# Session recommender: sparse graph propagation over items, attention, and item scores

A Trainium2 kernel in raw Bass, and a series of changes to it. Each change is traced through the code, then its result is given.

After sorting the edges into tiles by destination bucket, the kernel runs two propagation layers over the tiles in chunks of `T` = 24. GPSIMD gathers embedding rows into 48 `msg` slots, each counted on its own `s_g` semaphore. VectorE builds a scaled one-hot row block from the iota in `bank[7]`, TensorE multiplies the gathered rows by it into a PSUM bank, and VectorE adds that bank into `acc` at an offset loaded at run time. The semaphores `s_S`, `s_mm` and `s_acc` link the one-hot, the product and the add of each tile, while ScalarE's `fetch` refills the tile metadata and releases gathers through `s_mr`. After the layers, session rows are gathered from `combined`, weighted by attention, and multiplied with the normalised item table to give scores.

## The kernel

This version passes the check below. Parts that the changes do not touch are left out, as marked.

~~~python
from contextlib import ExitStack
import concourse.bass as bass
from concourse import mybir
ALU = mybir.AluOpType
ACT = mybir.ActivationFunctionType
AX_X = mybir.AxisListType.X
F32 = mybir.dt.float32
BF16 = mybir.dt.bfloat16
I32 = mybir.dt.int32
I16 = mybir.dt.int16
P = 128
W_K = 12.0
EPS = 1e-12
LAYERS = 2
def ge(eng, sem, value):
    if isinstance(value, int) and value <= 0:
        return
    eng.wait_ge(sem, value)
def recommender_program(nc, items, inputs, alias, features, adj_row, adj_col, adj_val, emb,
                        w_1, w_2, glu1_w, glu1_b, glu2_w, out):
    B, L = items.shape
    N, D = emb.shape
    E = adj_row.shape[0]
    BT = B // P
    BUCKET = 256
    NB = -(-N // BUCKET)
    ROWS = NB * BUCKET
    COLS = E // P
    TAIL = E - COLS * P
    C = 8
    CA = 6
    SG = 8
    GR = -(-(COLS + 1) // (C * SG))
    R = 4
    NK = -(-(SG * C * P + NB * (R - 1)) // (R * P))
    LC = NK * R
    GC = SG * C
    H = GC // 2
    SKIP = NK // 2 + 1
    RANK = 19
    BIG = float(2 ** 23)
    KEPT = 7
    LAST = -(-(COLS + 1 - (GR - 1) * GC) // C)
    NKL = -(-(LAST * C * P + NB * (R - 1)) // (R * P)) // 2 * 2 + 1
    LCL = NKL * R
    SKIPL = NKL // 2 + 1
    FIRST = (LC - LCL) // (2 * R)
    Q = 4
    ECOLS = (GR * SG + Q) * C
    assert GR % 2 == 1 and C == 8 and NB == 49 and 1 < LAST < SG and SG % Q == 0
    assert SG * C * P + NB * (R - 1) + SKIP * R <= (P - 1) * LC and LC == 2 * (SKIP * R - 2)
    assert LAST * C * P + NB * (R - 1) + SKIPL * R <= (P - 1) * LCL and LCL == 2 * (SKIPL * R - 2)
    assert (LC - LCL) % (2 * R) == 0 and NKL < NK
    T = 24
    NT = -(-((E + GR * NB * (R - 1) + NB * (P - 1)) // P) // T) * T
    NST = NT // T
    FAR = float(2 ** 20)
    SR, PR, LEAD = 8, 4, 4
    PACE, AHEAD = 8, 12
    OPEN, NORMS = 5, 8
    assert NT <= N and NST % 2 == 0 and SG % Q == 0 and D == P and 0 < TAIL < P and T % SR == 0 and SR % PR == 0 and LEAD <= PR
    LOOP = 2 * min(NST // 2 - 1, L // 2, NB // 2)
    LG = 4
    NG = -(-L // LG)
    NR = 4
    NS = -(-N // 512)
    REM = N - (NS - 1) * 512
    assert 2 * NG >= NS
    TC = [T * (NST * n // 3) for n in range(4)]
    FITS = "a tile's offset is 256 times the buckets that begin at or before it, less one: 0 to ROWS - 256"
    assert T % 4 == 0 and max(TC[n + 1] - TC[n] for n in range(3)) <= 512
    with ExitStack() as ctx:
        def sb(name, shape, dt=F32):
            return ctx.enter_context(nc.sbuf_tensor(name, shape, dt))
        def sem(name):
            return ctx.enter_context(nc.semaphore(name))
        slots = nc.dram_tensor("sorted_edges", [NT * P // R, 2 * R], F32).ap()
        table1 = nc.dram_tensor("table1", [ROWS, D], F32).ap()
        combined = nc.dram_tensor("combined", [ROWS, D], F32).ap()
        acc = sb("acc", [P, ROWS])
        big = sb("big", [P, ROWS])
        ring = sb("ring", [P, 2 * L * D])
        at = [0]
        def carve(base, words, dt=F32):
            v = base[:, at[0]:at[0] + words]
            at[0] += words
            return v if dt == F32 else v.bitcast(dt)
        e_row = carve(big, ECOLS, I32)
        e_col = carve(big, ECOLS, I32)
# ... lines 90 to 215 left out
        g1T = sb("g1T", [D, D])
        g2T = sb("g2T", [D, D])
        b1c = sb("b1c", [D, 1])
        erow = sb("erow", [L, D])
        eT = sb("eT", [D, L])
        posb = sb("posb", [D, L])
        bank = [ctx.enter_context(nc.psum_tensor(f"bank{i}", [P, 512], F32)) for i in range(8)]
        row_p = bank[0][:, 0:P]
        row_c = bank[1][:, 0:LC]
        def in_bank(bt, k, q):
            return bank[q + (2 * (k % 2) if bt == 0 else 0)]
        def octv(b):
            return bank[b][:, 0:NB * C].rearrange("p (b t) -> p b t", t=C)
        def group_bank(g):
            return bank[4 + 2 * (g % 2)]
        s_edge = sem("s_edge")
        s_sess = sem("s_sess")
        s_wts = sem("s_wts")
        s_cst = sem("s_cst")
# ... lines 235 to 265 left out
        s_mtc = sem("s_mtc")
        s_mta = sem("s_mta")
        s_meta = sem("s_meta")
        s_meta0 = sem("s_meta0")
        s_mr = sem("s_mr")
        s_mrdy = sem("s_mrdy")
        s_iota = sem("s_iota")
        s_g = [sem(f"s_g{u}") for u in range(2 * T)]
        s_S = sem("s_S")
        s_mm = sem("s_mm")
        s_acc = sem("s_acc")
        s_t1 = sem("s_t1")
        s_t1a = sem("s_t1a")
        s_t1v = sem("s_t1v")
        s_t1w = sem("s_t1w")
        s_eld = sem("s_eld")
        s_fld = sem("s_fld")
        s_fz = sem("s_fz")
        s_ec = sem("s_ec")
        s_eT = sem("s_eT")
        s_ea = sem("s_ea")
        s_t2 = sem("s_t2")
        s_g2r = sem("s_g2r")
# ... lines 289 to 301 left out
        s_sid = sem("s_sid")
        s_sq = s_g[0:2 * NG]
        s_x = sem("s_x")
        s_xc = sem("s_xc")
# ... lines 306 to 327 left out
        GRP = 7
# ... lines 329 to 384 left out
        def _(pool):
            pool.iota(iota_bc[:, :, :], [[1, NB], [0, GC]], base=0, channel_multiplier=0,
                      allow_small_or_imprecise_dtypes=True).then_inc(s_cst, 1)
            pool.memset(onesb[:, :], 1.0).then_inc(s_cst, 1)
            pool.memset(ones[:, :], 1.0).then_inc(s_cst, 1)
            pool.memset(ident[:, :], 0.0).then_inc(s_cst, 1)
            pool.wait_ge(s_cst, 4)
            pool.affine_select(out=ident[:, :], in_=ident[:, :], compare_op=ALU.not_equal, fill=1.0, base=0,
# ... lines 393 to 396 left out
            pool.iota(tile_iota[:, :], [[1, NT]], base=0, channel_multiplier=0,
                      allow_small_or_imprecise_dtypes=True).then_inc(s_cst, 1)
            pool.iota(iota_p[:, :], [[1, P]], base=0, channel_multiplier=0,
                      allow_small_or_imprecise_dtypes=True).then_inc(s_cst, 1)
            pool.iota(iota_c[:, :, :], [[1, LC], [0, C]], base=-(LC // 2), channel_multiplier=0,
                      allow_small_or_imprecise_dtypes=True).then_inc(s_cst, 1)
            pool.iota(block_at[:, :], [[R, NK], [LC, P]], base=-SKIP * R, channel_multiplier=0,
                      allow_small_or_imprecise_dtypes=True).then_inc(s_cst, 1)
            pool.iota(block_id[:, :], [[1, NK]], base=-SKIP, channel_multiplier=NK,
                      allow_small_or_imprecise_dtypes=True).then_inc(s_cst, 1)
            pool.iota(iota_r[:, :], [[1, BUCKET]], base=0, channel_multiplier=0,
                      allow_small_or_imprecise_dtypes=True).then_inc(s_cst, 1)
            pool.iota(iota_l[:, :], [[1, L]], base=0, channel_multiplier=0,
                      allow_small_or_imprecise_dtypes=True).then_inc(s_cst, 1)
            pool.wait_ge(s_cst, 11)
            pool.memset(block_id[0:1, 0:SKIP], FAR).then_inc(s_cst, 1)
            pool.iota(blank[:, :, 0:1], [[BUCKET, NT], [0, 1]], base=0, channel_multiplier=0,
                      allow_small_or_imprecise_dtypes=True).then_inc(s_blank, 1)
            pool.memset(blank[:, :, 1:2], 0.0).then_inc(s_blank, 1)
            def opened(n, waits):
                pool.wait_ge(s_gate, n + 1)
                for s, v in waits:
                    ge(pool, s, v)
                pool.tensor_tensor(gate[:, 0:1], gate[:, 1:2], gate[:, 1:2], ALU.add).then_inc(s_gate, 1)
            def scatter(g, h, blocks=NK, skip=0):
                opened(g, [(s_gev, g + 3), (s_to, g + 2)])
                for k in range(blocks):
                    pool.indirect_dma_start(slots, bass.IndirectOffsetOnAxis(block_to[:, h, k:k + 1], 0),
                                            moved[:, h, (skip + k) * R:(skip + k + 1) * R, :].rearrange("p r w -> p (r w)"), None,
                                            bounds_check=NT * P // R - 1, oob_is_err=False).then_inc(s_sct, 16)
                pool.wait_ge(s_free, g + 3)
                pool.wait_ge(s_sct, 16 * (NK * g + blocks))
                pool.tensor_tensor(gate[:, 2:3], gate[:, 1:2], gate[:, 1:2], ALU.add).then_inc(s_free, 1)
            pool.wait_ge(s_ls, 1)
            pool.iota(block_at_l[:, :], [[R, NKL], [LCL, P]], base=-SKIPL * R, channel_multiplier=0,
                      allow_small_or_imprecise_dtypes=True).then_inc(s_lat, 1)
            pool.iota(block_id_l[:, :], [[1, NKL]], base=-SKIPL, channel_multiplier=NKL,
                      allow_small_or_imprecise_dtypes=True).then_inc(s_lat, 1)
            pool.wait_ge(s_lat, 2)
            pool.memset(block_id_l[0:1, 0:SKIPL], FAR).then_inc(s_lat, 1)
            pool.sem_inc(s_free, 3)
            pool.wait_ge(s_zero, 16)
            with pool.Fori(0, GR // 2) as i:
                for h in range(2):
                    scatter(2 * i + h, h)
            scatter(GR - 1, 0, NKL, FIRST)
            def gather_step(layer, source, c, h):
                pool.wait_ge(s_mr, NST * layer + c + 1)
                for u in range(T):
                    s = h * T + u
                    if u % PACE == 0:
                        ge(pool, s_mm, NT * layer + T * c + u - AHEAD)
                    pool.indirect_dma_start(msg[:, s, :], None, source,
                                            bass.IndirectOffsetOnAxis(cring[:, s:s + 1], 0)).then_inc(s_g[s], 16)
            for layer, source in enumerate((emb, table1)):
                if layer:
                    pool.wait_ge(s_t1w, 16 * (NB // GRP))
                for c in range(NST):
                    gather_step(layer, source, c, c % 2)
            pool.wait_ge(s_cw, 16 * (NB // GRP))
            pool.wait_ge(s_sid, 1)
            for bt in range(BT):
                half = bt % 2
                for l in range(L):
                    if l % LG == 0:
                        k = l // LG
                        if bt == 0:
                            ge(pool, s_gnT, min(NB, NORMS * (k - OPEN)))
                        else:
                            ge(pool, s_x, NG * bt + k - OPEN)
                        if bt >= 2:
                            pool.wait_ge(s_wd, L * (bt - 2) + min(L, LG * (k + 1)))
                    pool.indirect_dma_start(seq[:, half, l, :], None, combined,
                                            bass.IndirectOffsetOnAxis(sidi[:, l, bt:bt + 1], 0)
                                            ).then_inc(s_sq[half * NG + l // LG], 16)
        @block.scalar
        def _(act):
# ... lines 474 to 493 left out
            def evacuate(g, h):
                act.wait_ge(s_free, g + 2)
                act.copy(moved[:, h, :, :].rearrange("p c w -> p w c"),
                         group_bank(h)[:, 0:2 * LC].rearrange("p (w c) -> p w c", w=2)).then_inc(s_gev, 1)
            def payloads(g, s, h):
# ... lines 499 to 502 left out
                for t in range(CA):
                    if s == 1 and t == C // 4:
                        act.wait_ge(s_pm, SG * g + Q)
                        evacuate(g - 1, 1 - h)
                    for q, what in enumerate((code, e_val)):
                        last = act.activation(at_c[:, r, t, q, :], hot_c[:, r, :, t], ACT.Copy,
                                              scale=what[:, bass.ds(n * C + t, 1)])
                    last.then_inc(s_val, 1)
            with act.Fori(0, GR // 2) as i:
                for h in range(2):
                    for s in range(SG):
                        payloads(2 * i + h, s, h)
            for s in range(LAST):
                payloads(GR - 1, s, 0)
            act.wait_ge(s_pm, SG * (GR - 1) + LAST + Q)
            evacuate(GR - 1, 0)
            def fetch(layer, c, h):
                ge(act, s_mm, NT * layer + T * (c - 1))
                act.copy(mlo[:, h * T:(h + 1) * T], m_lo[:, bass.ds(c * T, T)])
                act.copy(mval[:, h * T:(h + 1) * T], m_val[:, bass.ds(c * T, T)])
                act.copy(cring[:, h * T:(h + 1) * T], m_col[:, bass.ds(c * T, T)]).then_inc(s_mr, 1)
            act.wait_ge(s_to, GR + 1)
            act.activation(acc[:, :], ones[:, 0:1].broadcast_to([P, ROWS]), ACT.Copy, scale=0.0).then_inc(s_az, 1)
            act.copy(bank[7][:, 0:BUCKET], iota_r[:, :]).then_inc(s_iota, 1)
            for m in range(-(-NT // P)):
                w = min(P, NT - P * m)
                act.wait_ge(s_mtr, m + 1)
                act.copy(m_val[:, m * P:m * P + w], bank[2 + m % 2][:, 0:w]).then_inc(s_mta, 1)
# ... lines 531 to 536 left out
            fetch(0, 1, 1)
            with act.Fori(1, NST // 2) as i:
                for h in range(2):
                    fetch(0, 2 * i + h, h)
# ... lines 541 to 546 left out
            def emb_rows(c, h):
                act.wait_ge(s_eT, c + 1)
                act.copy(idle[:, h:h + 1], ones[:, 0:1])
                act.copy(gnr[:, h, :, :], big_rows[:, bass.ds(2 * c, 2), :]).then_inc(s_ec, 1)
            with act.Fori(0, LOOP // 2) as i:
                for h in range(2):
# ... lines 553 to 559 left out
            for g in range(NB):
                act.wait_ge(s_t2, g + 1)
                act.copy(acc[:, 2 * D * g:2 * D * (g + 1)], bank[g % 4][:, 0:2 * D]).then_inc(s_g2r, 1)
            act.wait_ge(s_g2r, NB)
            for g in range(0, NB, 2):
# ... lines 565 to 579 left out
            def tanh_step(bt, k):
                m, w = NG * bt + k, min(LG, L - LG * k)
                act.wait_ge(s_z, m + 1)
                ge(act, s_y, NG * (bt - 1) + k + 1)
                for j in range(w):
                    l = LG * k + j
                    last = act.activation(nh1[:, l * P:(l + 1) * P], in_bank(bt, k, 1)[:, j * P:(j + 1) * P],
                                          ACT.Tanh, bias=posb[:, L - 1 - l:L - l])
                last.then_inc(s_th, 1)
            def read_in(bt, k):
                if bt >= BT:
                    return
                m, w = NG * bt + k, min(LG, L - LG * k)
                if k < NG:
                    act.wait_ge(s_x, m + 1)
                    ge(act, s_z, m - 1)
                    act.copy(xT[:, m % 2, 0:w * P], in_bank(bt, k, 0)[:, 0:w * P]).then_inc(s_xc, 1)
                if k:
                    tanh_step(bt, k - 1)
# ... lines 599 to 619 left out
        def _(dve):
# ... lines 621 to 627 left out
            def link(ins):
                chain[0] += 1
                ins.then_inc(s_v, 1)
                dve.wait_ge(s_v, chain[0])
# ... lines 632 to 636 left out
            def hot_buckets(g):
                dve.tensor_tensor(hot_b[:, :, :], iota_bc[:, :, :],
                                  bkt[:, bass.ds(g * GC, GC)].unsqueeze(1).broadcast_to([P, NB, GC]),
                                  ALU.is_equal).then_inc(s_oh, 1)
            def count_group(g):
                dve.tensor_tensor(kept[:, g, :, :] if g < KEPT else tally[:, g % 2, :, :], iota_bc[:, :, :],
                                  bkt[:, g * GC:(g + 1) * GC].unsqueeze(1).broadcast_to([P, NB, GC]),
                                  ALU.is_equal).then_inc(s_oh1, 1)
# ... lines 645 to 692 left out
            def hot_columns(g, s, h):
                n, r = SG * g + s, s % Q
                dve.wait_ge(s_val, CA * n + CA)
                dve.tensor_tensor(hot_c[:, r, :, :], row_c.unsqueeze(2).broadcast_to([P, LC, C]),
                                  place_c[:, h, s * C:(s + 1) * C].unsqueeze(1).broadcast_to([P, LC, C]),
                                  ALU.is_equal).then_inc(s_hc, 1)
            def hot_partitions(g, s, h):
                n, r = SG * g + s, s % Q
                dve.wait_ge(s_pm, n + 1)
                dve.tensor_tensor(at_p[:, r, :, :], row_p.unsqueeze(1).broadcast_to([P, C, P]),
                                  place_p[:, h, s * C:(s + 1) * C].unsqueeze(2).broadcast_to([P, C, P]),
                                  ALU.is_equal).then_inc(s_hp, 1)
            def last_columns(g, s):
                n, r = SG * g + s, s % Q
                dve.wait_ge(s_hc, n + 1)
                dve.tensor_tensor(at_c[:, r, CA:C, :, :],
                                  hot_c[:, r, :, CA:C].rearrange("p n t -> p t n").unsqueeze(2).broadcast_to([P, C - CA, 2, LC]),
                                  pays[:, bass.ds(n * C + CA, C - CA), :].unsqueeze(3).broadcast_to([P, C - CA, 2, LC]),
                                  ALU.mult).then_inc(s_valv, 1)
            def edges_before(g):
                dve.wait_ge(s_pre, g + 1)
                dve.tensor_reduce(ahead[:, :], octv(5), AX_X, ALU.add).then_inc(s_rk, 1)
            def first_places(g):
                dve.wait_ge(s_rk, RANK * g + 1)
                dve.scalar_tensor_tensor(first[:, :], ahead[:, :], 1.0,
                                         lstart[:, bass.ds(g, 1), 0:NB].rearrange("p o b -> p (o b)"),
                                         ALU.add, ALU.add).then_inc(s_rk, 1)
            def first_rounded(g):
                dve.wait_ge(s_rk, RANK * g + 2)
                dve.tensor_scalar(round_1[:, :], first[:, :], 1.0 / P, BIG, ALU.mult, ALU.add).then_inc(s_rk, 1)
            def first_high(g):
                dve.wait_ge(s_rk, RANK * g + 3)
                dve.tensor_scalar(pairs[:, :, 0:1], round_1[:, :].unsqueeze(2), BIG, None, ALU.subtract).then_inc(s_rk, 1)
            def first_low(g):
                dve.wait_ge(s_rk, RANK * g + 4)
                dve.scalar_tensor_tensor(pairs[:, :, 1:2], pairs[:, :, 0:1], -float(P), first[:, :].unsqueeze(2),
                                         ALU.mult, ALU.add).then_inc(s_rk, 1)
            def pair_counts(g, hot):
                dve.tensor_tensor(pairs[:, :, 2:H + 2], hot[:, :, 0:H], hot[:, :, H:GC], ALU.add).then_inc(s_rk, 1)
            def lane_scan(g):
                dve.wait_ge(s_rk, RANK * g + 6)
                dve.tensor_tensor_scan(summed[:, :, :].rearrange("p b t -> p (b t)"),
                                       carry[:, :, :].rearrange("p b t -> p (b t)"),
                                       pairs[:, :, :].rearrange("p b t -> p (b t)"), 0.0, ALU.mult, ALU.add
                                       ).then_inc(s_rk, 1)
            def second_of_pair(g, hot):
                dve.wait_ge(s_rk, RANK * g + 7)
                dve.tensor_tensor(lane[:, :, H:GC], summed[:, :, 2:H + 2], hot[:, :, H:GC], ALU.mult).then_inc(s_rk, 1)
            def first_of_pair(g, hot):
                dve.tensor_tensor(lane[:, :, 0:H], summed[:, :, 2:H + 2], hot[:, :, H:GC], ALU.subtract).then_inc(s_rk, 1)
            def own_bucket(g, hot):
                dve.wait_ge(s_rk, RANK * g + 9)
                dve.tensor_tensor(lane[:, :, 0:H], lane[:, :, 0:H], hot[:, :, 0:H], ALU.mult).then_inc(s_rk, 1)
# ... lines 746 to 755 left out
            def place_rounded(g, width):
                dve.wait_ge(s_rk, RANK * g + 16)
                dve.tensor_scalar(round_2[:, :], posf[:, :], (1.0 / width) * (1.0 + 2.0 ** -16), BIG, ALU.mult, ALU.add
                                  ).then_inc(s_rk, 1)
            def place_partition(g, h):
                dve.wait_ge(s_rk, RANK * g + 17)
                dve.tensor_scalar(place_p[:, h, :], round_2[:, :], BIG, None, ALU.subtract).then_inc(s_rk, 1)
            def place_column(g, h, width):
                dve.wait_ge(s_rk, RANK * g + 18)
                dve.scalar_tensor_tensor(place_c[:, h, :], place_p[:, h, :], -float(width), posf[:, :],
                                         ALU.mult, ALU.add).then_inc(s_rk, 1)
            def begun_buckets(g, grid, blocks):
                dve.tensor_copy(dsnow[:, :], dscol[:, bass.ds(g, 1)])
                dve.tensor_scalar(begun[0:NB + 1, 0:blocks * P], grid[0:NB + 1, :], lscol[:, bass.ds(g, 1)], None,
                                  ALU.is_ge).then_inc(s_bg, 1)
            def targets(g, h, number, blocks):
                dve.wait_ge(s_dst, g + 2)
                dve.wait_ge(s_free, g + 2)
                dve.tensor_tensor(block_to[:, h, 0:blocks], bank[7][:, 0:blocks], number[:, :], ALU.add).then_inc(s_to, 1)
# ... lines 775 to 857 left out
            def decode(a, b, n):
                dve.wait_ge(s_mtc, n)
                dve.tensor_single_scalar(m_col[:, a:b], m_code[:, a:b], BUCKET.bit_length() - 1, ALU.arith_shift_right)
                link(dve.tensor_single_scalar(m_code[:, a:b], m_code[:, a:b], BUCKET - 1, ALU.bitwise_and))
                dve.tensor_copy(m_lo[:, a:b], m_code[:, a:b]).then_inc(s_mrdy, 1)
            for m in range(-(-NT // P)):
                w = min(P, NT - P * m)
                dve.wait_ge(s_mtr, m + 1)
                dve.tensor_copy(m_code[:, m * P:m * P + w], bank[m % 2][:, 0:w]).then_inc(s_mtc, 1)
                if m == 0:
                    decode(0, T, 1)
            decode(T, NT, -(-NT // P))
            def one_hot(layer, it, u):
                dve.wait_ge(s_g[u], 16 * ((NST // 2) * layer + it + 1))
                dve.tensor_scalar(onehot[:, u % SR, :], bank[7][:, 0:BUCKET], mlo[:, u:u + 1], mval[:, u:u + 1],
                                  ALU.is_equal, ALU.mult).then_inc(s_S, 1)
            def session_inputs():
                dve.wait_ge(s_sess, 48)
                dve.tensor_copy(al_f[:, :, :], al_i[:, :, :])
                link(dve.tensor_copy(it_f[:, :, :], it_i[:, :, :]))
                link(dve.tensor_scalar(it_n[:, :, :], it_f[:, :, :], 0.0, float(N), ALU.is_lt, ALU.mult))
                link(dve.tensor_tensor(it_f[:, :, :], it_f[:, :, :], it_n[:, :, :], ALU.add))
                link(dve.tensor_scalar(it_n[:, :, :], it_f[:, :, :], 0.0, float(N - 1), ALU.max, ALU.min))
                link(dve.tensor_scalar(mask[:, :, :], in_i[:, :, :], 0.0, None, ALU.not_equal))
                link(dve.tensor_reduce(mcnt[:, :], mask[:, :, :], AX_X, ALU.add))
                link(dve.reciprocal(mrec[:, :], mcnt[:, :]))
                for bt in range(BT):
                    link(dve.tensor_scalar(maskn[:, bt, :], mask[:, bt, :], mrec[:, bt:bt + 1], None, ALU.mult))
            def session_rows(l, v):
                dve.wait_ge(s_v, v + l)
                for bt in range(BT):
                    last = dve.scalar_tensor_tensor(junkl[:, bt, :], iota_l[:, :], al_f[:, bt, bass.ds(l, 1)],
                                                    it_n[:, bt, :], ALU.is_equal, ALU.mult,
                                                    accum_out=sidf[:, bass.ds(l, 1), bt])
                last.then_inc(s_v, 1)
            def add_embeddings(c, h):
                dve.wait_ge(s_eT, c + 3)
                dve.wait_ge(s_acc, NT + T * (c + 1) + 1)
                dve.tensor_tensor(acc[:, bass.ds(2 * D * c, 2 * D)], acc[:, bass.ds(2 * D * c, 2 * D)],
                                  bank[5 + h][:, 0:2 * D], ALU.add).then_inc(s_ea, 1)
            def round_step(layer, c, it, h, last=False):
                _, offs = nc.values_load_multi_w_load_instructions(
                    tile_off[:, bass.ds(c * T, T)], engines=[mybir.EngineType.DVE],
                    min_val=0, max_val=ROWS - BUCKET, skip_runtime_bounds_check_because=FITS)
                for u in range(T):
                    j = NT * layer + T * c + u
                    off = offs[u]
                    dve.wait_ge(s_mm, j + 1)
                    dve.wait_ge(s_acc, j + 1)
                    if layer and u == 0:
                        dve.wait_ge(s_ea, c + 2 if not isinstance(c, int) else min(c, NB) + 2)
                    dve.tensor_tensor(acc[:, bass.ds(off, BUCKET)], acc[:, bass.ds(off, BUCKET)],
                                      bank[u % PR][:, 0:BUCKET], ALU.add).then_inc(s_acc, 1)
                    if not last or u + LEAD < T:
                        one_hot(layer, it + (1 if h == 1 and u + LEAD >= T else 0), (h * T + u + LEAD) % (2 * T))
                if layer == 0 and not (isinstance(c, int) and c >= L):
                    session_rows(c, v1)
                if layer == 1 and not (isinstance(c, int) and c >= NB):
                    add_embeddings(c, h)
            dve.sem_inc(s_acc, 1)
            dve.wait_ge(s_az, 3)
            dve.wait_ge(s_iota, 1)
            for layer in range(LAYERS):
                for u in range(LEAD):
                    one_hot(layer, 0, u)
                if layer == 0:
                    session_inputs()
                    v1 = chain[0]
                else:
                    dve.sem_inc(s_ea, 2)
                with dve.Fori(0, LOOP // 2) as i:
                    for h in range(2):
                        round_step(layer, 2 * i + h, i, h)
                for c in range(LOOP, NST):
                    round_step(layer, c, c // 2, c % 2, last=(c == NST - 1))
                if layer == 0:
                    chain[0] += L
                    dve.wait_ge(s_v, chain[0])
                    dve.tensor_copy(sidi[:, :, :], sidf[:, :, :]).then_inc(s_sid, 1)
                    for g in range(1, NB, 2):
                        dve.wait_ge(s_t1, g + 1)
                        dve.tensor_copy(big[:, 2 * D * g:2 * D * (g + 1)], bank[g % 4][:, 0:2 * D]).then_inc(s_t1v, 1)
                    dve.wait_ge(s_t1w, 16 * (NB // GRP))
                    dve.memset(big_rows[:, emb_full, :], 0.0).then_inc(s_fz, 1)
            dve.wait_ge(s_fld, 32)
            dve.wait_ge(s_mm, LAYERS * NT)
            for g in range(NB):
                cols = slice(2 * D * g, 2 * D * (g + 1))
                dve.wait_ge(s_g2r, g + 1)
                dve.scalar_tensor_tensor(ring[:, cols], acc[:, cols], 1.0 / (LAYERS + 1), big[:, cols],
                                         ALU.mult, ALU.add).then_inc(s_cmb, 1)
            v2 = chain[0]
            dve.wait_ge(s_cmb, NB)
            for n in range(2 * (NB // 2)):
                g = 2 * (n // 2) + 1
                cols = slice((2 * g + n % 2) * D, (2 * g + n % 2 + 1) * D)
                ge(dve, s_v, v2 + n - 3)
                last = dve.tensor_tensor_reduce(hsum[:, n % 4, :], acc[:, cols], acc[:, cols],
                                                1.0 / (LAYERS + 1) ** 2, 0.0, ALU.mult, ALU.add,
                                                ssq[:, 2 * g + n % 2:2 * g + n % 2 + 1]).then_inc(s_v, 1)
                chain[0] += 1
            dve.wait_ge(s_v, chain[0])
            dve.sem_inc(s_sqv, 1)
            dve.wait_ge(s_nrm, 1)
            dve.tensor_scalar(ginv[:, :], ginv[:, :], EPS, None, ALU.max).then_inc(s_gi, 1)
            dve.wait_ge(s_gi, 1)
            dve.reciprocal(ginv[:, :], ginv[:, :]).then_inc(s_gi, 1)
            dve.wait_ge(s_gi, 2)
            dve.tensor_scalar(ginv2[:, :], ginv[:, :], 1.0 / (LAYERS + 1), None, ALU.mult).then_inc(s_gi, 1)
            for g in range(NB):
                dve.wait_ge(s_gnT, g + 1)
                dve.tensor_copy(acc[:, 2 * D * g:2 * D * (g + 1)], bank[5 + g % 2][:, 0:2 * D]).then_inc(s_gnc, 1)
            dve.wait_ge(s_cw, 16 * (NB // GRP))
            def read_in(bt, k):
                if bt >= BT or k == NG:
                    return
                dve.wait_ge(s_sq[bt % 2 * NG + k], 16 * (NST + min(LG, L - LG * k) * (bt // 2 + 1)))
                dve.wait_ge(s_v, chain[0])
                for l in range(LG * k, min(L, LG * k + LG)):
                    if l >= 2:
                        dve.wait_ge(s_v, h_at[l - 2])
                        last = dve.scalar_tensor_tensor(hsum[:, l % 4, :], seq[:, bt % 2, l, :],
                                                        maskn[:, bt, l:l + 1], hsum[:, (l - 2) % 4, :],
                                                        ALU.mult, ALU.add)
                    else:
                        last = dve.tensor_scalar(hsum[:, l, :], seq[:, bt % 2, l, :], maskn[:, bt, l:l + 1],
                                                 None, ALU.mult)
                    last.then_inc(s_v, 1)
                    chain[0] += 1
                    h_at[l] = chain[0]
                if k == NG - 1:
                    dve.wait_ge(s_v, chain[0])
                    if bt:
                        dve.wait_ge(s_hT, bt)
                    dve.tensor_tensor(hrow[:, :], hsum[:, (L - 1) % 4, :], hsum[:, (L - 2) % 4, :],
                                      ALU.add).then_inc(s_hs, 1)
            def weigh(bt, k):
                m, w = NG * bt + k, min(LG, L - LG * k)
                dve.wait_ge(s_bt, m + 1)
                dve.tensor_tensor(beta[:, LG * k:LG * k + w], bank[(4, 7)[m % 2]][:, 0:w],
                                  mask[:, bt, LG * k:LG * k + w], ALU.mult).then_inc(s_bm, 1)
                dve.wait_ge(s_bm, m + 1)
                for l in range(LG * k, LG * k + w):
                    if l >= 2:
                        dve.wait_ge(s_wd, L * bt + l - 1)
                        last = dve.scalar_tensor_tensor(sess[:, l % 4, :], seq[:, bt % 2, l, :], beta[:, l:l + 1],
                                                        sess[:, (l - 2) % 4, :], ALU.mult, ALU.add)
                    else:
                        last = dve.tensor_scalar(sess[:, l, :], seq[:, bt % 2, l, :], beta[:, l:l + 1], None, ALU.mult)
                    last.then_inc(s_wd, 1)
# ... lines 1008 to 1050 left out
        def _(pe):
            pe.wait_ge(s_wts, 112)
            pe.wait_ge(s_cst, 6)
            pe.transpose(bank[5][:, 0:D], g1[:, :], ident[:, :]).then_inc(s_wT, 1)
            pe.transpose(bank[5][:, D:2 * D], g2[:, :], ident[:, :]).then_inc(s_wT, 1)
            pe.transpose(bank[5][:, 2 * D:2 * D + L], erow[:, :], ident[0:L, 0:L]).then_inc(s_wT, 1)
            pe.wait_ge(s_wTc, 3)
            pe.matmul(bank[6][:, 0:L], w1a[:, :], eT[:, :], start=True, stop=True).then_inc(s_pos, 1)
            pe.wait_ge(s_posc, 1)
            for g in range(GR):
# ... lines 1061 to 1079 left out
            def edges_before(g, hot):
                if hot is hot_b:
                    pe.wait_ge(s_oh, g - KEPT + 1)
                for s in range(SG):
                    last = pe.matmul(octv(5), lower[:, :], hot[:, :, s * C:(s + 1) * C],
                                     start=(s == 0), stop=(s == SG - 1))
                last.then_inc(s_pre, 1)
# ... lines 1087 to 1100 left out
            def bucket_steps(g, blocks=NK):
                pe.wait_ge(s_bg, g + 1)
                for k in range(blocks):
                    last = pe.matmul(bank[7][:, k:k + 1], begun[0:NB + 1, k * P:(k + 1) * P], dsnow[:, :],
                                     start=True, stop=True)
                last.then_inc(s_dst, 1)
            pe.wait_ge(s_az, 2)
            pe.sem_inc(s_dst, 1)
            pe.sem_inc(s_gev, 1)
            pe.sem_inc(s_pm, Q)
            edges_before(0, kept[:, 0])
            def sort_group(g, h, hot):
                for s in range(SG):
                    permute(g, s, h, SG)
                    if s == 0:
                        edges_before(g + 1, hot)
                    elif s == 4:
                        bucket_steps(g)
# ... lines 1119 to 1128 left out
            for m in range(-(-NT // P)):
                if m == 1:
                    pe.wait_ge(s_meta, 32)
                w = min(P, NT - P * m)
                ge(pe, s_mtc, m - 1)
                ge(pe, s_mta, m - 1)
                for q in range(2):
                    last = pe.transpose(bank[2 * q + m % 2][:, 0:w], sorted_rows[0:w, m, :, q], ident[0:w, 0:w])
                last.then_inc(s_mtr, 1)
            pe.wait_ge(s_mtc, -(-NT // P))
            pe.wait_ge(s_mta, -(-NT // P))
            def transpose_embeddings(c, h):
                pe.wait_ge(s_ec, c + 1)
                pe.wait_ge(s_ea, c + 1)
                for q in range(2):
                    last = pe.transpose(bank[5 + h][:, q * D:(q + 1) * D], gnr[:, h, q, :], ident[:, :])
                last.then_inc(s_eT, 1)
            def products(layer, c, h):
                for u in range(T):
                    j = NT * layer + T * c + u
                    pe.wait_ge(s_S, j + 1)
                    pe.matmul(bank[u % PR][:, 0:BUCKET], msg[:, h * T + u, :], onehot[:, u % SR, :],
                              start=True, stop=True).then_inc(s_mm, 1)
            for layer in range(LAYERS):
                if layer == 1:
                    pe.sem_inc(s_eT, 2)
                for c in range(2):
                    products(layer, c, c)
                    if layer == 1:
                        transpose_embeddings(c, c)
                with pe.Fori(1, LOOP // 2) as i:
                    for h in range(2):
                        products(layer, 2 * i + h, h)
                        if layer == 1:
                            transpose_embeddings(2 * i + h, h)
                for c in range(LOOP, NST):
                    products(layer, c, c % 2)
                    if layer == 1 and c < NB:
                        transpose_embeddings(c, c % 2)
                pe.wait_ge(s_acc, NT * (layer + 1) + 1)
                if layer == 1:
                    pe.wait_ge(s_ea, NB + 2)
                for g in range(NB):
                    if layer == 0:
                        ge(pe, (s_t1a, s_t1v)[g % 2], g // 2 - 1)
                    else:
                        ge(pe, s_g2r, g - 3)
                    for q in range(2):
                        last = pe.transpose(bank[g % 4][:, q * D:(q + 1) * D],
                                            acc[:, (2 * g + q) * D:(2 * g + q + 1) * D], ident[:, :])
                    last.then_inc((s_t1, s_t2)[layer], 1)
            pe.wait_ge(s_g2r, NB)
            for g in range(NB):
                pe.wait_ge(s_gn, g + 1)
                ge(pe, s_gnc, g - 1)
                for q in range(2):
                    last = pe.transpose(bank[5 + g % 2][:, q * D:(q + 1) * D], normed[:, g % NR, q, :], ident[:, :])
                last.then_inc(s_gnT, 1)
            def first_product(bt, k):
                m, w = NG * bt + k, min(LG, L - LG * k)
                pe.wait_ge(s_xc, m + 1)
                ge(pe, s_th, m if bt else m - 1)
                pe.matmul(in_bank(bt, k, 1)[:, 0:w * P], w1b[:, :], xT[:, m % 2, 0:w * P], start=True, stop=True).then_inc(s_z, 1)
            def rows_in(bt, k):
                if bt >= BT:
                    return
                m, w = NG * bt + k, min(LG, L - LG * k)
                pe.wait_ge(s_sq[bt % 2 * NG + k], 16 * (NST + w * (bt // 2 + 1)))
                ge(pe, s_xc, m if bt else m - 1)
                for j in range(w):
                    last = pe.transpose(in_bank(bt, k, 0)[:, j * P:(j + 1) * P], seq[:, bt % 2, LG * k + j, :], ident[:, :])
                last.then_inc(s_x, 1)
            def read_out(bt, k):
                m, w = NG * bt + k, min(LG, L - LG * k)
                pe.wait_ge(s_sg, m + 1)
                ge(pe, s_bm, m - 1)
                for j in range(w):
                    last = pe.matmul(bank[(4, 7)[m % 2]][:, j:j + 1], nh2[:, m % 2, j * P:(j + 1) * P], w2c[:, :],
                                     start=True, stop=True)
                last.then_inc(s_bt, 1)
            def scores(bt, n):
                if bt < 0 or n >= NS:
                    return
                w = 512 if n < NS - 1 else REM
                if n % 2:
                    ge(pe, s_scv, (NS // 2) * bt + n // 2)
                else:
                    ge(pe, s_sca, (-(-NS // 2)) * bt + n // 2)
                pe.matmul(bank[5 + n % 2][:, 0:w], selT[:, :], acc[:, 512 * n:512 * n + w],
                          start=True, stop=True).then_inc(s_sc, 1)
            for k in range(NG):
                rows_in(0, k)
# ... lines 1221 to 1223 left out
            for w in range(BT + 1):
                if w < BT:
                    pe.wait_ge(s_hs, w + 1)
                    ge(pe, s_bm, NG * w)
                    pe.transpose(bank[4][:, P:2 * P], hrow[:, :], ident[:, :]).then_inc(s_hT, 1)
                    pe.wait_ge(s_hsc, w + 1)
                    pe.matmul(bank[7][:, P:2 * P], g2T[:, :], hsT[:, :], start=True, stop=True).then_inc(s_p2, 1)
                for k in range(NG):
                    if w < BT:
# ... lines 1233 to 1241 left out
                        pe.matmul(bank[2 + m % 2][:, 0:n], g1T[:, :], nh1[:, k * LG * P:k * LG * P + n],
                                  start=True, stop=True).then_inc(s_y, 1)
                    rows_in(w + 1, k)
                    if w and k == 0:
                        pe.wait_ge(s_sn, 5 * w)
                        pe.transpose(bank[4][:, 2 * P:3 * P], sess[:, 1, :], ident[:, :]).then_inc(s_sT, 1)
                        pe.wait_ge(s_sTc, w)
                        pe.wait_ge(s_gnc, NB)
# ... lines 1250 to 1257 left out
_INS = ["r_items", "r_inputs", "r_alias_inputs", "L0_rec_item_features", "L0_rec_adj_row", "L0_rec_adj_col",
        "L0_rec_adj_val", "L0_rec_emb", "L0_rec_w_1", "L0_rec_w_2", "L0_rec_glu1_w", "L0_rec_glu1_b", "L0_rec_glu2_w"]
def kernel(**inputs):
# ... lines 1261 to 1266 left out
    for name in _INS:
        a = _np.ascontiguousarray(inputs[name])
        arrays[f"in_{name}"] = a
        args.append(nc.dram_tensor(f"in_{name}", a.shape, _mybir.dt.from_np(a.dtype), kind="ExternalInput").ap())
    shape = (inputs["r_items"].shape[0], inputs["L0_rec_emb"].shape[0])
    args.append(nc.dram_tensor("scores", shape, _mybir.dt.float32, kind="ExternalOutput").ap())
# ... lines 1273 to 1276 left out
~~~

## The check

Each version is built for the chip and then run in the instruction-level simulator with its race detector on. The run must end, and the outputs must be finite and agree with the reference within bounds. A version can fail by a data race (a PSUM bank conflict among them), a semaphore race, a deadlock, NaN or inf, wrong values, a read of memory that it has not written, or a refusal by the build. The simulator fills memory that was never written with NaN and refuses most reads of bytes that still belong to an earlier tile.

## Change 1, to the kernel above

~~~diff
--- before.py
+++ after.py
@@ -57,6 +57,9 @@
     FAR = float(2 ** 20)
     SR, PR, LEAD = 8, 4, 4
     PACE, AHEAD = 8, 12
+    M = 6
+    PER = NT // M
+    assert T % M == 0 and NT % M == 0
     OPEN, NORMS = 5, 8
     assert NT <= N and NST % 2 == 0 and SG % Q == 0 and D == P and 0 < TAIL < P and T % SR == 0 and SR % PR == 0 and LEAD <= PR
     LOOP = 2 * min(NST // 2 - 1, L // 2, NB // 2)
@@ -272,8 +275,8 @@
         s_iota = sem("s_iota")
         s_g = [sem(f"s_g{u}") for u in range(2 * T)]
         s_S = sem("s_S")
-        s_mm = sem("s_mm")
-        s_acc = sem("s_acc")
+        s_mm = [sem(f"s_mm{m}") for m in range(M)]
+        s_acc = [sem(f"s_acc{m}") for m in range(M)]
         s_t1 = sem("s_t1")
         s_t1a = sem("s_t1a")
         s_t1v = sem("s_t1v")
@@ -445,7 +448,9 @@
                 for u in range(T):
                     s = h * T + u
                     if u % PACE == 0:
-                        ge(pool, s_mm, NT * layer + T * c + u - AHEAD)
+                        done = NT * layer + T * c + u - AHEAD
+                        if done > 0:
+                            pool.wait_ge(s_mm[(done - 1) % M], (done - 1) // M + 1)
                     pool.indirect_dma_start(msg[:, s, :], None, source,
                                             bass.IndirectOffsetOnAxis(cring[:, s:s + 1], 0)).then_inc(s_g[s], 16)
             for layer, source in enumerate((emb, table1)):
@@ -517,7 +522,7 @@
             act.wait_ge(s_pm, SG * (GR - 1) + LAST + Q)
             evacuate(GR - 1, 0)
             def fetch(layer, c, h):
-                ge(act, s_mm, NT * layer + T * (c - 1))
+                ge(act, s_mm[M - 1], PER * layer + T // M * (c - 1))
                 act.copy(mlo[:, h * T:(h + 1) * T], m_lo[:, bass.ds(c * T, T)])
                 act.copy(mval[:, h * T:(h + 1) * T], m_val[:, bass.ds(c * T, T)])
                 act.copy(cring[:, h * T:(h + 1) * T], m_col[:, bass.ds(c * T, T)]).then_inc(s_mr, 1)
@@ -892,29 +897,33 @@
                 last.then_inc(s_v, 1)
             def add_embeddings(c, h):
                 dve.wait_ge(s_eT, c + 3)
-                dve.wait_ge(s_acc, NT + T * (c + 1) + 1)
+                dve.wait_ge(s_acc[M - 1], PER + T // M * (c + 1) + 1)
                 dve.tensor_tensor(acc[:, bass.ds(2 * D * c, 2 * D)], acc[:, bass.ds(2 * D * c, 2 * D)],
                                   bank[5 + h][:, 0:2 * D], ALU.add).then_inc(s_ea, 1)
+            def turns(layer, it, n):
+                return it * (2 * T // M) + (PER * layer + n)
             def round_step(layer, c, it, h, last=False):
                 _, offs = nc.values_load_multi_w_load_instructions(
                     tile_off[:, bass.ds(c * T, T)], engines=[mybir.EngineType.DVE],
                     min_val=0, max_val=ROWS - BUCKET, skip_runtime_bounds_check_because=FITS)
                 for u in range(T):
-                    j = NT * layer + T * c + u
+                    s = h * T + u
+                    before = (s - 1) % M
                     off = offs[u]
-                    dve.wait_ge(s_mm, j + 1)
-                    dve.wait_ge(s_acc, j + 1)
                     if layer and u == 0:
                         dve.wait_ge(s_ea, c + 2 if not isinstance(c, int) else min(c, NB) + 2)
-                    dve.tensor_tensor(acc[:, bass.ds(off, BUCKET)], acc[:, bass.ds(off, BUCKET)],
-                                      bank[u % PR][:, 0:BUCKET], ALU.add).then_inc(s_acc, 1)
+                    dve.wait_ge(s_acc[before], turns(layer, it, (s - 1) // M + 1 + (before == M - 1)))
+                    add = dve.tensor_tensor(acc[:, bass.ds(off, BUCKET)], acc[:, bass.ds(off, BUCKET)],
+                                            bank[u % PR][:, 0:BUCKET], ALU.add)
+                    add._wait_ge(s_mm[s % M], dve.lower_val(turns(layer, it, s // M + 1)))
+                    add.then_inc(s_acc[s % M], 1)
                     if not last or u + LEAD < T:
                         one_hot(layer, it + (1 if h == 1 and u + LEAD >= T else 0), (h * T + u + LEAD) % (2 * T))
                 if layer == 0 and not (isinstance(c, int) and c >= L):
                     session_rows(c, v1)
                 if layer == 1 and not (isinstance(c, int) and c >= NB):
                     add_embeddings(c, h)
-            dve.sem_inc(s_acc, 1)
+            dve.sem_inc(s_acc[M - 1], 1)
             dve.wait_ge(s_az, 3)
             dve.wait_ge(s_iota, 1)
             for layer in range(LAYERS):
@@ -940,7 +949,7 @@
                     dve.wait_ge(s_t1w, 16 * (NB // GRP))
                     dve.memset(big_rows[:, emb_full, :], 0.0).then_inc(s_fz, 1)
             dve.wait_ge(s_fld, 32)
-            dve.wait_ge(s_mm, LAYERS * NT)
+            dve.wait_ge(s_mm[M - 1], LAYERS * PER)
             for g in range(NB):
                 cols = slice(2 * D * g, 2 * D * (g + 1))
                 dve.wait_ge(s_g2r, g + 1)
@@ -1148,7 +1157,7 @@
                     j = NT * layer + T * c + u
                     pe.wait_ge(s_S, j + 1)
                     pe.matmul(bank[u % PR][:, 0:BUCKET], msg[:, h * T + u, :], onehot[:, u % SR, :],
-                              start=True, stop=True).then_inc(s_mm, 1)
+                              start=True, stop=True).then_inc(s_mm[u % M], 1)
             for layer in range(LAYERS):
                 if layer == 1:
                     pe.sem_inc(s_eT, 2)
@@ -1165,7 +1174,7 @@
                     products(layer, c, c % 2)
                     if layer == 1 and c < NB:
                         transpose_embeddings(c, c % 2)
-                pe.wait_ge(s_acc, NT * (layer + 1) + 1)
+                pe.wait_ge(s_acc[M - 1], PER * (layer + 1) + 1)
                 if layer == 1:
                     pe.wait_ge(s_ea, NB + 2)
                 for g in range(NB):
~~~

The change splits `s_mm` and `s_acc` into `M` semaphores each, taken in turn by tile, and attaches the product wait to the add itself in `round_step`. Two things are to be checked: whether every count from `turns` names exactly the previous add or the matching matmul, and whether `one_hot` still overwrites an `onehot` slot only after the matmul reading it has finished.

`products` increments `s_mm[u % M]`. Both `T` = 24 and `NT` are multiples of 6, so the tile with running number j over both layers makes increment j // 6 + 1 of semaphore j % 6. In `round_step`, j equals `NT * layer` + 48 * `it` + `s`, and `turns(layer, it, s // M + 1)` is 8 * `it` + `PER * layer` + `s // M` + 1, the same number. For the previous add the count is that of j - 1. When `s` is a multiple of 6, `before` is 5, and the added 1 matches `dve.sem_inc(s_acc[M - 1], 1)`; at j = 0 the wait is for that 1 alone. Each count names one instruction.

With `SR` 8 and `LEAD` 4, the `one_hot` behind add j fills slot (j + 4) % 8, last read by matmul j - 4. Add j - 4 stands earlier on the in-order DVE queue and carries `add._wait_ge` for that matmul's own increment. Layer 1's first four one-hots stand behind every layer-0 add. Each overwrite follows its reader.

Verdict: it passes the check.

Result: the version passed the check.

## Change 2, on top of change 1

~~~diff
--- before.py
+++ after.py
@@ -55,11 +55,15 @@
     NT = -(-((E + GR * NB * (R - 1) + NB * (P - 1)) // P) // T) * T
     NST = NT // T
     FAR = float(2 ** 20)
-    SR, PR, LEAD = 8, 4, 4
+    SR, PR, LEAD = 8, 8, 8
     PACE, AHEAD = 8, 12
     M = 6
-    PER = NT // M
-    assert T % M == 0 and NT % M == 0
+    NU = -(-((E + GR * NB * (R - 1) + NB * (P - 1)) // P) // M) * M
+    PER = NU // M
+    assert T % M == 0 and NT - T < NU <= NT
+    def tiles_of(c):
+        return min(T, NU - T * c) if isinstance(c, int) else T
+    FED = [len(range(u, NU, 2 * T)) for u in range(2 * T)]
     OPEN, NORMS = 5, 8
     assert NT <= N and NST % 2 == 0 and SG % Q == 0 and D == P and 0 < TAIL < P and T % SR == 0 and SR % PR == 0 and LEAD <= PR
     LOOP = 2 * min(NST // 2 - 1, L // 2, NB // 2)
@@ -225,6 +229,8 @@
         bank = [ctx.enter_context(nc.psum_tensor(f"bank{i}", [P, 512], F32)) for i in range(8)]
         row_p = bank[0][:, 0:P]
         row_c = bank[1][:, 0:LC]
+        def sum_of(u):
+            return bank[u % PR // 2][:, u % 2 * BUCKET:u % 2 * BUCKET + BUCKET]
         def in_bank(bt, k, q):
             return bank[q + (2 * (k % 2) if bt == 0 else 0)]
         def octv(b):
@@ -445,10 +451,10 @@
             scatter(GR - 1, 0, NKL, FIRST)
             def gather_step(layer, source, c, h):
                 pool.wait_ge(s_mr, NST * layer + c + 1)
-                for u in range(T):
+                for u in range(tiles_of(c)):
                     s = h * T + u
                     if u % PACE == 0:
-                        done = NT * layer + T * c + u - AHEAD
+                        done = NU * layer + T * c + u - AHEAD
                         if done > 0:
                             pool.wait_ge(s_mm[(done - 1) % M], (done - 1) // M + 1)
                     pool.indirect_dma_start(msg[:, s, :], None, source,
@@ -873,7 +879,7 @@
                     decode(0, T, 1)
             decode(T, NT, -(-NT // P))
             def one_hot(layer, it, u):
-                dve.wait_ge(s_g[u], 16 * ((NST // 2) * layer + it + 1))
+                dve.wait_ge(s_g[u], 16 * (FED[u] * layer + it + 1))
                 dve.tensor_scalar(onehot[:, u % SR, :], bank[7][:, 0:BUCKET], mlo[:, u:u + 1], mval[:, u:u + 1],
                                   ALU.is_equal, ALU.mult).then_inc(s_S, 1)
             def session_inputs():
@@ -906,7 +912,7 @@
                 _, offs = nc.values_load_multi_w_load_instructions(
                     tile_off[:, bass.ds(c * T, T)], engines=[mybir.EngineType.DVE],
                     min_val=0, max_val=ROWS - BUCKET, skip_runtime_bounds_check_because=FITS)
-                for u in range(T):
+                for u in range(tiles_of(c)):
                     s = h * T + u
                     before = (s - 1) % M
                     off = offs[u]
@@ -914,10 +920,10 @@
                         dve.wait_ge(s_ea, c + 2 if not isinstance(c, int) else min(c, NB) + 2)
                     dve.wait_ge(s_acc[before], turns(layer, it, (s - 1) // M + 1 + (before == M - 1)))
                     add = dve.tensor_tensor(acc[:, bass.ds(off, BUCKET)], acc[:, bass.ds(off, BUCKET)],
-                                            bank[u % PR][:, 0:BUCKET], ALU.add)
+                                            sum_of(u), ALU.add)
                     add._wait_ge(s_mm[s % M], dve.lower_val(turns(layer, it, s // M + 1)))
                     add.then_inc(s_acc[s % M], 1)
-                    if not last or u + LEAD < T:
+                    if not last or u + LEAD < tiles_of(c):
                         one_hot(layer, it + (1 if h == 1 and u + LEAD >= T else 0), (h * T + u + LEAD) % (2 * T))
                 if layer == 0 and not (isinstance(c, int) and c >= L):
                     session_rows(c, v1)
@@ -980,7 +986,7 @@
             def read_in(bt, k):
                 if bt >= BT or k == NG:
                     return
-                dve.wait_ge(s_sq[bt % 2 * NG + k], 16 * (NST + min(LG, L - LG * k) * (bt // 2 + 1)))
+                dve.wait_ge(s_sq[bt % 2 * NG + k], 16 * (LAYERS * FED[bt % 2 * NG + k] + min(LG, L - LG * k) * (bt // 2 + 1)))
                 dve.wait_ge(s_v, chain[0])
                 for l in range(LG * k, min(L, LG * k + LG)):
                     if l >= 2:
@@ -1153,10 +1159,10 @@
                     last = pe.transpose(bank[5 + h][:, q * D:(q + 1) * D], gnr[:, h, q, :], ident[:, :])
                 last.then_inc(s_eT, 1)
             def products(layer, c, h):
-                for u in range(T):
-                    j = NT * layer + T * c + u
+                for u in range(tiles_of(c)):
+                    j = NU * layer + T * c + u
                     pe.wait_ge(s_S, j + 1)
-                    pe.matmul(bank[u % PR][:, 0:BUCKET], msg[:, h * T + u, :], onehot[:, u % SR, :],
+                    pe.matmul(sum_of(u), msg[:, h * T + u, :], onehot[:, u % SR, :],
                               start=True, stop=True).then_inc(s_mm[u % M], 1)
             for layer in range(LAYERS):
                 if layer == 1:
@@ -1202,7 +1208,7 @@
                 if bt >= BT:
                     return
                 m, w = NG * bt + k, min(LG, L - LG * k)
-                pe.wait_ge(s_sq[bt % 2 * NG + k], 16 * (NST + w * (bt // 2 + 1)))
+                pe.wait_ge(s_sq[bt % 2 * NG + k], 16 * (LAYERS * FED[bt % 2 * NG + k] + w * (bt // 2 + 1)))
                 ge(pe, s_xc, m if bt else m - 1)
                 for j in range(w):
                     last = pe.transpose(in_bank(bt, k, 0)[:, j * P:(j + 1) * P], seq[:, bt % 2, LG * k + j, :], ident[:, :])
~~~

The change raises `PR` and `LEAD` to 8, packs two tile sums per PSUM bank through `sum_of`, and trims each layer to `NU` tiles. Two things are to be checked: whether a matmul never writes one half of a bank while the DVE reads the other half, and whether `one_hot`, running `LEAD` tiles ahead, names only tiles that the shortened last chunk gathers.

`sum_of(u)` returns `bank[u % PR // 2]`, so tiles 0 and 1 take columns 0 to 255 and 256 to 511 of `bank[0]`. Before the loop the DVE queues `one_hot` for 0 to 7. Matmul 1 waits only for `s_S` at 2 and then writes the upper half. Add 0 reads the lower half after waiting for `s_mm[0]` at 1, which is matmul 0's increment; on the DVE, add 1 is the first to wait for `s_mm[1]`.

No wait therefore orders matmul 1's write against add 0's read. Separate columns do not help: the Trainium skill's PSUM page forbids two engines in one bank and 32-partition quadrant at once, and both use all 128 partitions. The pairing returns later, since `one_hot` 8, queued between adds 0 and 1, releases matmul 8 onto the lower half while add 1 reads the upper.

`NU` is a multiple of 6 above `NT - T`, so the last chunk holds 6 to 24 tiles, and the chunk before it names positions 0 to 7. A chunk of six would leave two ungathered, but that chunk ends the layer; `bank[0]` is contested at its first tiles.

Verdict: it fails with a data race.

Result: the version failed with a data race.

~~~text
PsumBankConflict: PSUM bank conflict (core 0): DVE READ(bank0) and the earlier PE WRITE(bank0) both use PSUM bank 0, partitions 0-31, and nothing orders them: the earlier instruction is PE instruction #1860 and engine DVE is only synchronized with PE instructions through #1859. Two engines may not access one 2048-byte PSUM bank within the same 32-partition quadrant at the same time, reads included and whether or not their bytes overlap (here partitions 0-127 on PE and 0-127 on DVE): the bank is one single-ported RAM per partition and the hardware does not arbitrate. On trn2 the NEFF runs to completion and NRT reports TRAINIUM_NC_ERROR_TYPE_PSUM_COLLISION (NRT_EXEC_COMPLETED_WITH_ERR, code 1004), a colliding read can return corrupted data and a colliding Activation or DVE write is mostly dropped; measured for every pairing of a PE write, an Activation read or write and a DVE read or write in one block, clean across quadrants and across banks. Order the two with a semaphore wait, or put them on different banks. (neuron-cc's scheduler fences such pairs, in a pass concourse does not run; Tile serializes the accesses to each PSUM bank.)
[cut]
~~~

## Change 3, on top of change 1

This one passes the check and is taken as given; later changes start from it.

~~~diff
--- before.py
+++ after.py
@@ -55,11 +55,14 @@
     NT = -(-((E + GR * NB * (R - 1) + NB * (P - 1)) // P) // T) * T
     NST = NT // T
     FAR = float(2 ** 20)
-    SR, PR, LEAD = 8, 4, 4
-    PACE, AHEAD = 8, 12
+    SR, PR, LEAD = 6, 6, 6
     M = 6
-    PER = NT // M
-    assert T % M == 0 and NT % M == 0
+    NU = -(-((E + GR * NB * (R - 1) + NB * (P - 1)) // P) // M) * M
+    PER = NU // M
+    assert T % M == 0 and NT - T < NU <= NT
+    def tiles_of(c):
+        return min(T, NU - T * c) if isinstance(c, int) else T
+    FED = [len(range(u, NU, 2 * T)) for u in range(2 * T)]
     OPEN, NORMS = 5, 8
     assert NT <= N and NST % 2 == 0 and SG % Q == 0 and D == P and 0 < TAIL < P and T % SR == 0 and SR % PR == 0 and LEAD <= PR
     LOOP = 2 * min(NST // 2 - 1, L // 2, NB // 2)
@@ -225,6 +228,8 @@
         bank = [ctx.enter_context(nc.psum_tensor(f"bank{i}", [P, 512], F32)) for i in range(8)]
         row_p = bank[0][:, 0:P]
         row_c = bank[1][:, 0:LC]
+        def sum_of(u):
+            return bank[u % PR // 2][:, u % 2 * BUCKET:u % 2 * BUCKET + BUCKET]
         def in_bank(bt, k, q):
             return bank[q + (2 * (k % 2) if bt == 0 else 0)]
         def octv(b):
@@ -445,12 +450,8 @@
             scatter(GR - 1, 0, NKL, FIRST)
             def gather_step(layer, source, c, h):
                 pool.wait_ge(s_mr, NST * layer + c + 1)
-                for u in range(T):
+                for u in range(tiles_of(c)):
                     s = h * T + u
-                    if u % PACE == 0:
-                        done = NT * layer + T * c + u - AHEAD
-                        if done > 0:
-                            pool.wait_ge(s_mm[(done - 1) % M], (done - 1) // M + 1)
                     pool.indirect_dma_start(msg[:, s, :], None, source,
                                             bass.IndirectOffsetOnAxis(cring[:, s:s + 1], 0)).then_inc(s_g[s], 16)
             for layer, source in enumerate((emb, table1)):
@@ -873,7 +874,7 @@
                     decode(0, T, 1)
             decode(T, NT, -(-NT // P))
             def one_hot(layer, it, u):
-                dve.wait_ge(s_g[u], 16 * ((NST // 2) * layer + it + 1))
+                dve.wait_ge(s_g[u], 16 * (FED[u] * layer + it + 1))
                 dve.tensor_scalar(onehot[:, u % SR, :], bank[7][:, 0:BUCKET], mlo[:, u:u + 1], mval[:, u:u + 1],
                                   ALU.is_equal, ALU.mult).then_inc(s_S, 1)
             def session_inputs():
@@ -899,14 +900,14 @@
                 dve.wait_ge(s_eT, c + 3)
                 dve.wait_ge(s_acc[M - 1], PER + T // M * (c + 1) + 1)
                 dve.tensor_tensor(acc[:, bass.ds(2 * D * c, 2 * D)], acc[:, bass.ds(2 * D * c, 2 * D)],
-                                  bank[5 + h][:, 0:2 * D], ALU.add).then_inc(s_ea, 1)
+                                  bank[6][:, 0:2 * D], ALU.add).then_inc(s_ea, 1)
             def turns(layer, it, n):
                 return it * (2 * T // M) + (PER * layer + n)
             def round_step(layer, c, it, h, last=False):
                 _, offs = nc.values_load_multi_w_load_instructions(
                     tile_off[:, bass.ds(c * T, T)], engines=[mybir.EngineType.DVE],
                     min_val=0, max_val=ROWS - BUCKET, skip_runtime_bounds_check_because=FITS)
-                for u in range(T):
+                for u in range(tiles_of(c)):
                     s = h * T + u
                     before = (s - 1) % M
                     off = offs[u]
@@ -917,7 +918,7 @@
                                             bank[u % PR][:, 0:BUCKET], ALU.add)
                     add._wait_ge(s_mm[s % M], dve.lower_val(turns(layer, it, s // M + 1)))
                     add.then_inc(s_acc[s % M], 1)
-                    if not last or u + LEAD < T:
+                    if not last or u + LEAD < tiles_of(c):
                         one_hot(layer, it + (1 if h == 1 and u + LEAD >= T else 0), (h * T + u + LEAD) % (2 * T))
                 if layer == 0 and not (isinstance(c, int) and c >= L):
                     session_rows(c, v1)
@@ -980,7 +981,7 @@
             def read_in(bt, k):
                 if bt >= BT or k == NG:
                     return
-                dve.wait_ge(s_sq[bt % 2 * NG + k], 16 * (NST + min(LG, L - LG * k) * (bt // 2 + 1)))
+                dve.wait_ge(s_sq[bt % 2 * NG + k], 16 * (LAYERS * FED[bt % 2 * NG + k] + min(LG, L - LG * k) * (bt // 2 + 1)))
                 dve.wait_ge(s_v, chain[0])
                 for l in range(LG * k, min(L, LG * k + LG)):
                     if l >= 2:
@@ -1148,13 +1149,13 @@
             pe.wait_ge(s_mta, -(-NT // P))
             def transpose_embeddings(c, h):
                 pe.wait_ge(s_ec, c + 1)
-                pe.wait_ge(s_ea, c + 1)
+                pe.wait_ge(s_ea, c + 2)
                 for q in range(2):
-                    last = pe.transpose(bank[5 + h][:, q * D:(q + 1) * D], gnr[:, h, q, :], ident[:, :])
+                    last = pe.transpose(bank[6][:, q * D:(q + 1) * D], gnr[:, h, q, :], ident[:, :])
                 last.then_inc(s_eT, 1)
             def products(layer, c, h):
-                for u in range(T):
-                    j = NT * layer + T * c + u
+                for u in range(tiles_of(c)):
+                    j = NU * layer + T * c + u
                     pe.wait_ge(s_S, j + 1)
                     pe.matmul(bank[u % PR][:, 0:BUCKET], msg[:, h * T + u, :], onehot[:, u % SR, :],
                               start=True, stop=True).then_inc(s_mm[u % M], 1)
@@ -1202,7 +1203,7 @@
                 if bt >= BT:
                     return
                 m, w = NG * bt + k, min(LG, L - LG * k)
-                pe.wait_ge(s_sq[bt % 2 * NG + k], 16 * (NST + w * (bt // 2 + 1)))
+                pe.wait_ge(s_sq[bt % 2 * NG + k], 16 * (LAYERS * FED[bt % 2 * NG + k] + w * (bt // 2 + 1)))
                 ge(pe, s_xc, m if bt else m - 1)
                 for j in range(w):
                     last = pe.transpose(in_bank(bt, k, 0)[:, j * P:(j + 1) * P], seq[:, bt % 2, LG * k + j, :], ident[:, :])
~~~

## Change 4, on top of change 3

~~~diff
--- before.py
+++ after.py
@@ -55,7 +55,8 @@
     NT = -(-((E + GR * NB * (R - 1) + NB * (P - 1)) // P) // T) * T
     NST = NT // T
     FAR = float(2 ** 20)
-    SR, PR, LEAD = 6, 6, 6
+    SR, PR, LEAD = 8, 4, 4
+    PACE, AHEAD = 8, 12
     M = 6
     NU = -(-((E + GR * NB * (R - 1) + NB * (P - 1)) // P) // M) * M
     PER = NU // M
@@ -228,8 +229,6 @@
         bank = [ctx.enter_context(nc.psum_tensor(f"bank{i}", [P, 512], F32)) for i in range(8)]
         row_p = bank[0][:, 0:P]
         row_c = bank[1][:, 0:LC]
-        def sum_of(u):
-            return bank[u % PR // 2][:, u % 2 * BUCKET:u % 2 * BUCKET + BUCKET]
         def in_bank(bt, k, q):
             return bank[q + (2 * (k % 2) if bt == 0 else 0)]
         def octv(b):
@@ -452,6 +451,10 @@
                 pool.wait_ge(s_mr, NST * layer + c + 1)
                 for u in range(tiles_of(c)):
                     s = h * T + u
+                    if u % PACE == 0:
+                        done = NU * layer + T * c + u - AHEAD
+                        if done > 0:
+                            pool.wait_ge(s_mm[(done - 1) % M], (done - 1) // M + 1)
                     pool.indirect_dma_start(msg[:, s, :], None, source,
                                             bass.IndirectOffsetOnAxis(cring[:, s:s + 1], 0)).then_inc(s_g[s], 16)
             for layer, source in enumerate((emb, table1)):
~~~

The change returns `SR, PR, LEAD` to 8, 4, 4, restores the paced `s_mm` wait in `gather_step` counted in `NU`, and removes `sum_of`. Two things are to be checked: whether each paced wait names a matmul that can finish without the gathers held behind it, and whether four banks with `LEAD` of 4 let a matmul reuse a bank only after its add.

At `u` 0, 8 and 16, where `done` is positive, the Pool queue waits for matmul `done - 1`, which is 13 below the running number g of the next gather. Since 6 divides `T` and `NU`, `(done - 1) // M + 1` on `s_mm[(done - 1) % M]` is that matmul's own increment. It needs `one_hot` g - 13, which needs its own gather and, on the DVE queue, stands behind add g - 17 and lower-numbered one-hots. An `add_embeddings` on the way needs earlier adds, and transposes behind earlier matmuls. Every gather below g is already issued, across the layer boundary too, so no circle closes.

Matmul j waits for `s_S` at j + 1, the increment of `one_hot` j; each layer issues 4 + (`NU` - 4) of them, so the count holds in layer 1. That `one_hot` is queued directly after add j - 4, the last reader of `bank[u % PR]`. The Trainium skill's PSUM page states that VectorE's queue is strict FIFO and that an attached increment fires on completion, so at the increment of that `one_hot` the add in front of it has read its bank. Layer 1's first four one-hots follow every layer-0 add. Bank reuse is ordered.

Verdict: it passes the check.

Result: the version passed the check.

## Change 5, on top of change 3

~~~diff
--- before.py
+++ after.py
@@ -55,7 +55,7 @@
     NT = -(-((E + GR * NB * (R - 1) + NB * (P - 1)) // P) // T) * T
     NST = NT // T
     FAR = float(2 ** 20)
-    SR, PR, LEAD = 6, 6, 6
+    SR, PR, LEAD = 8, 8, 8
     M = 6
     NU = -(-((E + GR * NB * (R - 1) + NB * (P - 1)) // P) // M) * M
     PER = NU // M
@@ -228,8 +228,6 @@
         bank = [ctx.enter_context(nc.psum_tensor(f"bank{i}", [P, 512], F32)) for i in range(8)]
         row_p = bank[0][:, 0:P]
         row_c = bank[1][:, 0:LC]
-        def sum_of(u):
-            return bank[u % PR // 2][:, u % 2 * BUCKET:u % 2 * BUCKET + BUCKET]
         def in_bank(bt, k, q):
             return bank[q + (2 * (k % 2) if bt == 0 else 0)]
         def octv(b):
~~~

The change raises `SR`, `PR` and `LEAD` from 6 to 8 and removes the unused `sum_of`. Two things are to be checked: whether the banks selected by `bank[u % PR]` hold nothing else still needed, such as the iota in `bank[7]` and the transposes in `bank[6]`, and whether `one_hot`, running `LEAD` ahead, stays within the tiles of the last chunk.

`act.copy(bank[7][:, 0:BUCKET], iota_r[:, :])` places the iota once, and every `one_hot` reads `bank[7][:, 0:BUCKET]`. `products` writes `bank[u % PR][:, 0:BUCKET]`, which with `PR` 8 reaches `bank[7]` at `u` 7. The DVE queues `one_hot` 0 to 7 first, so `s_S` can reach 8 and release matmul 7. Then `round_step` runs add 0, which waits for `s_mm[0]` at 1, matmul 0's increment, and `one_hot` 8 follows, waiting only for `s_g[8]`.

Nothing on the DVE has waited for matmul 7, so its write and the read by `one_hot` 8 share `bank[7]` unordered. The write also replaces the iota with a product, so later comparisons would be against message sums. `bank[6]` is a second fault: `u` 6 writes where `transpose_embeddings` writes, but that transpose runs only in layer 1.

The last chunk holds 6 to 24 tiles by the assert on `NU`, and the chunk before it names positions 0 to 7; six tiles would leave two ungathered. That point lies at the layer's end, whereas `bank[7]` is contested in the first chunk.

Verdict: it fails with a data race.

Result: the version failed with a data race.

~~~text
PsumBankConflict: PSUM bank conflict (core 0): DVE READ(bank7) and the earlier PE WRITE(bank7) both use PSUM bank 7, partitions 0-31, and nothing orders them: the earlier instruction is PE instruction #1866 and engine DVE is only synchronized with PE instructions through #1859. Two engines may not access one 2048-byte PSUM bank within the same 32-partition quadrant at the same time, reads included and whether or not their bytes overlap (here partitions 0-127 on PE and 0-127 on DVE): the bank is one single-ported RAM per partition and the hardware does not arbitrate. On trn2 the NEFF runs to completion and NRT reports TRAINIUM_NC_ERROR_TYPE_PSUM_COLLISION (NRT_EXEC_COMPLETED_WITH_ERR, code 1004), a colliding read can return corrupted data and a colliding Activation or DVE write is mostly dropped; measured for every pairing of a PE write, an Activation read or write and a DVE read or write in one block, clean across quadrants and across banks. Order the two with a semaphore wait, or put them on different banks. (neuron-cc's scheduler fences such pairs, in a pass concourse does not run; Tile serializes the accesses to each PSUM bank.)
[cut]
~~~

## Change 6, on top of change 3

~~~diff
--- before.py
+++ after.py
@@ -56,6 +56,7 @@
     NST = NT // T
     FAR = float(2 ** 20)
     SR, PR, LEAD = 6, 6, 6
+    PACE, AHEAD = 8, 12
     M = 6
     NU = -(-((E + GR * NB * (R - 1) + NB * (P - 1)) // P) // M) * M
     PER = NU // M
@@ -228,8 +229,6 @@
         bank = [ctx.enter_context(nc.psum_tensor(f"bank{i}", [P, 512], F32)) for i in range(8)]
         row_p = bank[0][:, 0:P]
         row_c = bank[1][:, 0:LC]
-        def sum_of(u):
-            return bank[u % PR // 2][:, u % 2 * BUCKET:u % 2 * BUCKET + BUCKET]
         def in_bank(bt, k, q):
             return bank[q + (2 * (k % 2) if bt == 0 else 0)]
         def octv(b):
@@ -452,6 +451,10 @@
                 pool.wait_ge(s_mr, NST * layer + c + 1)
                 for u in range(tiles_of(c)):
                     s = h * T + u
+                    if u % PACE == 0:
+                        done = NU * layer + T * c + u - AHEAD
+                        if done > 0:
+                            pool.wait_ge(s_mm[(done - 1) % M], (done - 1) // M + 1)
                     pool.indirect_dma_start(msg[:, s, :], None, source,
                                             bass.IndirectOffsetOnAxis(cring[:, s:s + 1], 0)).then_inc(s_g[s], 16)
             for layer, source in enumerate((emb, table1)):
@@ -900,7 +903,7 @@
                 dve.wait_ge(s_eT, c + 3)
                 dve.wait_ge(s_acc[M - 1], PER + T // M * (c + 1) + 1)
                 dve.tensor_tensor(acc[:, bass.ds(2 * D * c, 2 * D)], acc[:, bass.ds(2 * D * c, 2 * D)],
-                                  bank[6][:, 0:2 * D], ALU.add).then_inc(s_ea, 1)
+                                  bank[5 + h][:, 0:2 * D], ALU.add).then_inc(s_ea, 1)
             def turns(layer, it, n):
                 return it * (2 * T // M) + (PER * layer + n)
             def round_step(layer, c, it, h, last=False):
~~~

The change restores the paced `s_mm` wait in `gather_step`, removes `sum_of`, and makes `add_embeddings` read `bank[5 + h]`. Two things are to be checked: whether each paced wait names a matmul that can finish without the gathers held behind it, and whether the bank that `add_embeddings` reads is, for both values of `h`, the one that `transpose_embeddings` wrote for that `c`.

At `u` 0, 8 and 16, where `done` is positive, Pool waits for matmul `done - 1`, which is 13 below the running number g of the next gather. With `LEAD` 6, its `one_hot` needs its own gather and stands behind add g - 19 and one-hots of lower numbers. All those gathers are already issued, and 6 divides `T` and `NU`, so the count is that matmul's own. No paced wait closes a circle.

`transpose_embeddings` writes `bank[6]` for both values of `h`. `add_embeddings` reads `bank[5 + h]`: `bank[6]` for `h` 1, but `bank[5]` for `h` 0. With `PR` 6, `bank[5]` receives the products of `u` 5, 11, 17 and 23, so the values read there are tile sums, not embeddings.

In layer 1, chunk 0, the step at `u` 23 queues the `one_hot` for tile 5 of chunk 1, and `add_embeddings(0, 0)` comes next. That `one_hot` raises `s_S` and releases the tile's matmul, PE having passed transpose 0 with `s_ea` at 2. `products` waits for `s_S` alone, never for `s_ea`, so the matmul writes `bank[5]` unordered against the DVE read of `bank[5]`.

Verdict: it fails with a data race.

Result: the version failed with a data race.

~~~text
PsumBankConflict: PSUM bank conflict (core 0): PE WRITE(bank5) and the earlier DVE READ(bank5) both use PSUM bank 5, partitions 0-31, and nothing orders them: the earlier instruction is DVE instruction #3778 and engine PE is only synchronized with DVE instructions through #3777. Two engines may not access one 2048-byte PSUM bank within the same 32-partition quadrant at the same time, reads included and whether or not their bytes overlap (here partitions 0-127 on DVE and 0-127 on PE): the bank is one single-ported RAM per partition and the hardware does not arbitrate. On trn2 the NEFF runs to completion and NRT reports TRAINIUM_NC_ERROR_TYPE_PSUM_COLLISION (NRT_EXEC_COMPLETED_WITH_ERR, code 1004), a colliding read can return corrupted data and a colliding Activation or DVE write is mostly dropped; measured for every pairing of a PE write, an Activation read or write and a DVE read or write in one block, clean across quadrants and across banks. Order the two with a semaphore wait, or put them on different banks. (neuron-cc's scheduler fences such pairs, in a pass concourse does not run; Tile serializes the accesses to each PSUM bank.)
[cut]
~~~
